# A change to a kernel

A Trainium2 kernel in raw Bass. Each change is traced through the code before it is run; then its result is given, and at the end why.

## The inputs

From the reference program:

~~~python
kernel_name = 'mk_adaln_ffn_d1_seqx_r8_1b8680'
~~~

The reference program's inputs, by name, type and shape:

~~~text
x: float32 [128, 32, 512]
itok_B_0_23: int32 [128]
L0_cond_W: float32 [512, 512]
L0_cond_b: float32 [512]
L0_cond_lora_As: float32 [32, 512, 16]
L0_cond_lora_Bs: float32 [32, 16, 512]
L0_ffn_qweight_gu: uint32 [64, 2752]
L0_ffn_qzeros_gu: uint32 [4, 344]
L0_ffn_scales_gu: float32 [4, 2752]
L0_ffn_g_idx_gu: int32 [512]
L0_ffn_qweight_down: uint32 [172, 512]
L0_ffn_qzeros_down: uint32 [10, 64]
L0_ffn_scales_down: float32 [10, 512]
L0_ffn_g_idx_down: int32 [1376]
~~~

## The kernel

This version passes the check below. Parts that the changes do not touch are left out, as marked.

~~~python
from contextlib import ExitStack
import concourse.bass as bass
from concourse import mybir
F32 = mybir.dt.float32
F32R = mybir.dt.float32r
BF16 = mybir.dt.bfloat16
I32 = mybir.dt.int32
U32 = mybir.dt.uint32
ALU = mybir.AluOpType
ACT = mybir.ActivationFunctionType
AX_X = mybir.AxisListType.X
P = 128
D = 512
KT = D // P
F = 1376
FT = -(-F // P)
# ... lines 17 to 19 left out
TN = 512
NT = TOKENS // TN
TILE_BATCHES = TN // T
LB = P // R
LN = LB * T
LG = TN // LN
LORA_SCALE = 2.0
NIBBLES = 8
GU_GROUPS = D // P
D_GROUPS = F // P
BANKS = 4
# ... lines 31 to 33 left out
EARLY = 6
SP_B = 4
LATE = 10
# ... lines 37 to 45 left out
def width(m):
    return min(P, F - m * P)
class BankOrder:
# ... lines 49 to 51 left out
    def add(self, part, names, repeats=1):
        assert repeats == 1 or len(names) % BANKS == 0
        places, uses, fills = {}, [0] * BANKS, 0
        for n, name in enumerate(names):
# ... lines 56 to 64 left out
    def bank(self, part, name):
        return self.parts[part][0][name][0]
    def filled(self, part, name, turn=0):
        places, fills, _ = self.parts[part]
        return turn * fills + places[name][1]
    def free(self, part, name, turn=0):
        places, _, uses = self.parts[part]
        bank, _, before = places[name]
        return turn * uses[bank] + before
    def taken(self, part, name, turn=0):
        return self.free(part, name, turn) + 1
def prologue_products():
    zero = [("zero", m, half) for m in range(FT) for half in range(2)]
    return zero[:2 * EARLY] + [("ranks",)] + zero[2 * EARLY:]
def tile_products(grouped, part):
    names = []
    for m in range(FT):
        if part == "first":
            names += [("down zero", m), ("down scale", m)]
        for g in range(GU_GROUPS if grouped else 1):
            names += [("gate", m, g), ("up", m, g)]
            if grouped and g < SCALED and (part != "first" or m >= 2):
                names.append(("down", m, g))
        if m == LORA_AT and part != "last":
            names.append(("ranks",))
# ... lines 90 to 98 left out
def additions(t, part, m):
    if m < 0:
        return FT * t - 2 if part != "first" else 0
    done = min(m + 1, 2) + max(m - 2, 0) + (m > RES_AT)
    return FT * t - 2 + done if part != "first" else max(done - 2, 0)
def bank_order(grouped):
    order = BankOrder()
    order.add("prologue", prologue_products())
# ... lines 107 to 109 left out
    order.add("first", tile_products(grouped, "first"))
# ... lines 111 to 113 left out
def adaln_ffn(nc, xT, slots, wcT, bias, lora_a, lora_b, q_gu, q_gu_tail, qz_gu, s_gu, s_gu_col,
              s_gu_col_tail, gidx_gu, q_d, qz_d, s_d, s_d_col, gidx_d, outT):
    with ExitStack() as ctx:
        def sb(name, shape, dt=F32):
            return ctx.enter_context(nc.sbuf_tensor(name, shape, dt))
        def sem(name):
            return ctx.enter_context(nc.semaphore(name))
        gu_w = sb("gu_w", [P, FT, 2, KT, P], F32R)
        d_hi = sb("d_hi", [P, FT, D], F32R)
        d_lo = sb("d_lo", [P, FT, D], F32R)
        wc_hi = sb("wc_hi", [P, KT, D], F32R)
        wc_lo = sb("wc_lo", [P, KT, D], F32R)
        x_in = sb("x_in", [P, KT, TN])
        x_hi = sb("x_hi", [P, KT, TN], F32R)
        x_lo = sb("x_lo", [P, KT, TN], F32R)
        res = sb("res", [P, KT, TN])
        y_hi = sb("y_hi", [P, KT, TN], F32R)
        y_lo = sb("y_lo", [P, KT, TN], F32R)
# ... lines 132 to 134 left out
        b_in = sb("b_in", [P, LG, D])
        b_hi = sb("b_hi", [P, LG, D], F32R)
        b_lo = sb("b_lo", [P, LG, D], F32R)
        mask = sb("mask", [P, LB, T], BF16)
        ranks = sb("ranks", [P, TN])
        ranks_hi = sb("ranks_hi", [P, TN], F32R)
        ranks_lo = sb("ranks_lo", [P, TN], F32R)
        acc = sb("acc", [P, 2, 2, TN])
        h_hi = sb("h_hi", [P, 2, TN], F32R)
        h_lo = sb("h_lo", [P, 2, TN], F32R)
        q_d_sb = sb("q_d_sb", [P, D_SLOTS, D], U32)
        q_gu_sb = sb("q_gu_sb", [P, 2, KT * P], U32)
        w_new = sb("w_new", [P, D_SLOTS, D])
        member = sb("member", [PARTS, D + F], BF16)
        scratch = sb("scratch", [P, F])
        z_d = sb("z_d", [D_GROUPS, D], BF16)
        s_d_parts = sb("s_d_parts", [PARTS, D], BF16)
        s_col = sb("s_col", [P, FT, 2, GU_GROUPS])
        s_d_col_sb = sb("s_d_col_sb", [P, SCALED, D_GROUPS])
        bias_sb = sb("bias_sb", [P, KT])
# ... lines 155 to 170 stand in the diff
        scale_rest = spare[2].bitcast(BF16)[0:PARTS, 0:D]
        s_gu_parts = spare[1].bitcast(BF16)[0:PARTS, 0:P]
        z_gu = scratch[0:GU_GROUPS, :].bitcast(BF16)
        unit = [scratch[:, j * TN:(j + 1) * TN] for j in range(SCALED)]
        early_sum = [q_gu_sb[:, j, :].bitcast(F32) for j in range(SCALED)]
        ring = ctx.enter_context(nc.psum_tensor("ring", [P, BANKS, TN], F32))
        down_ps = ctx.enter_context(nc.psum_tensor("down_ps", [P, KT, TN], F32))
        wc_in = [(q_gu_sb, q_d_sb)[k // 2][:, k % 2, :].bitcast(F32) for k in range(KT)]
        q_buffers = [buffer.rearrange("p a n -> p (a n)").bitcast(U32)
                     for buffer in (q_gu_sb, w_new, acc[:, 0], q_d_sb)]
        slots_loaded = sem("slots_loaded")
        gidx_gu_loaded = sem("gidx_gu_loaded")
        gidx_d_loaded = sem("gidx_d_loaded")
        qz_gu_loaded = sem("qz_gu_loaded")
        qz_d_loaded = sem("qz_d_loaded")
        s_d_loaded = sem("s_d_loaded")
        columns_loaded = sem("columns_loaded")
        wc_loaded = [sem(f"wc_loaded{k}") for k in range(KT)]
        x0_loaded = [sem(f"x0_loaded{k}") for k in range(KT)]
        x_loaded = sem("x_loaded")
        a_loaded = sem("a_loaded")
        b_loaded = sem("b_loaded")
        q_loaded = [sem(f"q_loaded{i}") for i in range(Q_SLOTS + 1)]
        qd_loaded = [sem(f"qd_loaded{i}") for i in range(D_SLOTS)]
        s_gu_loaded = sem("s_gu_loaded")
        added = [sem(f"added{j}") for j in range(SCALED)]
        w_moved = sem("w_moved")
# ... lines 198 to 203 stand in the diff
        dve_step = sem("dve_step")
        member_gu_made = sem("member_gu_made")
        member_d_made = sem("member_d_made")
        form_known = sem("form_known")
        zero_unpacked = sem("zero_unpacked")
        z_gu_made = sem("z_gu_made")
        z_d_made = sem("z_d_made")
        s_d_made = sem("s_d_made")
        s_gu_made = sem("s_gu_made")
        wc_hi_made = sem("wc_hi_made")
        wc_lo_made = sem("wc_lo_made")
        d_hi_made = sem("d_hi_made")
        d_lo_made = sem("d_lo_made")
        x_hi_made = sem("x_hi_made")
# ... lines 218 to 227 left out
        silu_made = sem("silu_made")
        h_made = sem("h_made")
# ... lines 230 to 235 left out
        taken = [sem(f"taken{b}") for b in range(BANKS)]
        SUMS = {True: range(SCALED, KT), False: range(KT)}
        STORES = {True: KT - SCALED + 1, False: KT}
        orders = {form: bank_order(form) for form in (True, False)}
        def in_both_forms(engine, run):
            engine.wait_ge(form_known, 1)
            odd = engine.value_load(odd_rows_i[0:1, 0:1], min_val=0, max_val=D)
            with engine.If(odd < 1):
# ... lines 244 to 246 left out
        def all_tiles(engine, run):
            run(0, "first", 0)
# ... lines 249 to 251 left out
        def columns_of(half, m):
            return slice(half * F + m * P, half * F + m * P + width(m))
        def q_place(part, m):
            if part == "prologue":
# ... lines 256 to 258 left out
        def words(part, m):
            return q_buffers[q_place(part, m)[0]][:, 0:2 * KT * width(m)]
# ... lines 261 to 275 left out
        def make_member(engine, settle, columns, groups, made):
            idx, wrap = gidx_float[:, columns], member[:, columns]
            settle(engine.tensor_copy(idx, gidx_sb[:, columns]))
            settle(engine.tensor_scalar(wrap, idx, 0.0, float(groups), ALU.is_lt, ALU.mult))
            settle(engine.tensor_tensor(idx, idx, wrap, ALU.add))
            settle(engine.tensor_scalar(idx, idx, 0.0, float(groups - 1), ALU.max, ALU.min))
            engine.tensor_scalar(member[:, columns], idx, group[0:PARTS, 0:1], None,
                                 ALU.is_equal).then_inc(made, 1)
        def side_by_side(ap, m):
            return ap.rearrange("p (k n) -> p k n", n=P)[:, :, 0:width(m)]
# ... lines 286 to 291 left out
        def _(sp):
            def load_x(t):
                sp.wait_ge(res_made, t)
                sp.dma_start(x_in[:], xT[:, bass.ds(t * TN, TN)].rearrange("(k p) n -> p k n", p=P)
# ... lines 296 to 301 left out
            def load_q(part, m):
                src = q_gu[m] if m < FT - 1 else q_gu_tail
                sp.dma_start(words(part, m),
                             src.unsqueeze(1).to_broadcast([P // NIBBLES, NIBBLES, src.shape[-1]])
                             ).then_inc(q_loaded[q_place(part, m)[0]], 16)
            def wait_taken(order, part, name):
                sp.wait_ge(taken[order.bank(part, name)], order.taken(part, name))
            def load_q_down(grouped, order, m):
                if m == 0 and not grouped:
                    wait_taken(order, "weights", ("zero", FT - 1, 1))
                if m >= D_SLOTS:
                    wait_taken(order, "first", ("down zero", m - D_SLOTS))
                rows = width(m) // NIBBLES
                src = q_d[m * P // NIBBLES:m * P // NIBBLES + rows, :]
                sp.dma_start(q_d_sb[0:width(m), m % D_SLOTS, :],
                             src.unsqueeze(1).to_broadcast([rows, NIBBLES, D])
# ... lines 318 to 323 stand in the diff
                if k == 0:
                    sp.dma_start(qz_gu_sb, qz_gu).then_inc(qz_gu_loaded, 16)
# ... lines 326 to 331 stand in the diff
                for _ in range(between):
                    b = next(batches)
                    gather_a(sp, b, slot_of(sp, 0, b))
                if m == 0:
                    sp.wait_ge(wc_lo_made, 2)
                elif m == 2:
                    sp.wait_ge(z_gu_made, NIBBLES)
                elif m >= Q_SLOTS:
                    wait_taken(orders[True], "prologue", ("zero", m - Q_SLOTS, 1))
                load_q("prologue", m)
            for m in range(EARLY, FT):
                b = TILE_BATCHES - SP_B + m - EARLY
                if b < TILE_BATCHES:
                    gather_b(sp, b, slot_of(sp, 0, b))
                if m == EARLY:
                    for part in (HI, MID, LO):
                        sp.dma_start(scale_in[part:part + D_GROUPS, :], s_d).then_inc(s_d_loaded, 16)
                    sp.dma_start(bias_sb[:], bias).then_inc(columns_loaded, 16)
                wait_taken(orders[True], "prologue", ("zero", m - Q_SLOTS, 1))
                load_q("prologue", m)
            sp.dma_start(s_d_col_sb[:], s_d_col).then_inc(columns_loaded, 16)
            sp.dma_start(s_col[:, 0:FT - 1, :, :], s_gu_col).then_inc(columns_loaded, 16)
            sp.dma_start(s_col[0:width(FT - 1), FT - 1, :, :], s_gu_col_tail).then_inc(columns_loaded, 16)
            def tiles(grouped):
                order, split_from = orders[grouped], SUMS[grouped][0] * P
                if not grouped:
                    for m in range(FT):
                        if m == 0:
                            wait_taken(order, "prologue", ("zero", (FT - 1) // Q_SLOTS * Q_SLOTS, 1))
# ... lines 361 to 363 left out
                        for half in range(2):
# ... lines 365 to 369 left out
                            for part in (HI, MID, LO):
                                sp.dma_start(scale_in[part:part + GU_GROUPS, 0:width(m)],
                                             s_gu[:, columns_of(half, m)]).then_inc(s_gu_loaded, 16)
                            wait_taken(order, "weights", ("scale", m, half))
                            sp.dma_start(gu_w[:, m, half, :, 0:width(m)].bitcast(F32),
                                         w_new[:, 0, 0:KT * width(m)].rearrange(
                                             "p (k n) -> p k n", k=KT)).then_inc(w_moved, 16)
                def store(t):
                    sums, tokens = SUMS[grouped], bass.ds(t * TN, TN)
# ... lines 379 to 383 left out
                    for i, j in enumerate(sums):
                        sp.wait_ge(out_made, len(sums) * t + i + 1)
                        sp.dma_start(outT[j * P:(j + 1) * P, tokens], res[:, j, :]).then_inc(out_stored, 16)
                def tile(t, part, turn):
                    if part == "first":
# ... lines 389 to 398 left out
                        if part == "loop":
                            sp.wait_ge(a_lo_made, LG * (t + 1))
                            sp.wait_ge(b_lo_made, t + 1)
                            gather(t + 1, range(GATHER_FIRST))
                        store(t - 1)
                        if part == "loop":
                            gather(t + 1, range(GATHER_FIRST, TILE_BATCHES))
                            load_x(t + 1)
                    if part == "last":
                        store(t)
                all_tiles(sp, tile)
                sp.wait_ge(out_stored, 16 * STORES[grouped] * NT)
            in_both_forms(sp, tiles)
        @block.gpsimd
# ... lines 413 to 425 stand in the diff
                               pattern=[[-R, LB], [0, T]], channel_multiplier=1).then_inc(mask_made, 1)
            pool.wait_ge(mask_made, 2)
            pool.affine_select(out=mask[:], in_=mask[:], compare_op=ALU.is_ge, fill=0.0, base=R - 1,
                               pattern=[[R, LB], [0, T]], channel_multiplier=-1).then_inc(mask_made, 1)
            steps = [0]
            def settle(instruction):
                steps[0] += 1
                instruction.then_inc(pool_step, 1)
                pool.wait_ge(pool_step, steps[0])
            pool.wait_ge(constants_made, 1)
            pool.wait_ge(gidx_d_loaded, 16)
            make_member(pool, settle, slice(D, D + F), D_GROUPS, member_d_made)
            def a_low(t):
                for g in range(LG):
                    pool.wait_ge(adapters_hi_made, (LG + 1) * t + g + 1)
                    pool.tensor_tensor(by_rank(a_lo[:, g]), by_slot(g), by_rank(a_hi[:, g].bitcast(F32)),
                                       ALU.subtract).then_inc(a_lo_made, 1)
            def b_low(t):
                pool.wait_ge(adapters_hi_made, (LG + 1) * (t + 1))
                pool.tensor_tensor(b_lo[:], b_in[:], b_hi[:].bitcast(F32),
                                   ALU.subtract).then_inc(b_lo_made, 1)
            def ranks_low(t):
                pool.wait_ge(ranks_hi_made, t + 1)
                pool.tensor_tensor(ranks_lo[:], ranks[:], ranks_hi[:].bitcast(F32),
                                   ALU.subtract).then_inc(ranks_lo_made, 1)
            a_low(0)
# ... lines 452 to 457 stand in the diff
                    pool.tensor_tensor(h_lo[0:n, m % 2], acc[0:n, m % 2, 1], h_hi[0:n, m % 2].bitcast(F32),
                                       ALU.subtract).then_inc(h_lo_made, 1)
                def add(t, part, turn, m, j):
                    sum_so_far = early_sum[j] if 2 < m <= RES_AT else res[:, j, :]
                    before = additions(t, part, m - 1) + (m == RES_AT + 1)
                    if not (isinstance(before, int) and before == 0):
                        pool.wait_ge(added[j], before)
                    bank = order.bank(part, ("down", m, j))
                    pool.wait_ge(taken[bank], order.taken(part, ("down", m, j), turn))
                    pool.tensor_tensor(sum_so_far, sum_so_far, unit[j], ALU.add).then_inc(added[j], 1)
                def add_early(t, part, j):
                    pool.wait_ge(added[j], additions(t, part, RES_AT))
                    pool.wait_ge(res_made, t + 1)
                    pool.tensor_tensor(res[:, j, :], res[:, j, :], early_sum[j],
                                       ALU.add).then_inc(added[j], 1)
                def tile(t, part, turn):
                    for m in range(FT):
                        if m >= 1:
                            h_low(t, m - 1)
                        if grouped and m != 2 and (part != "first" or m > 2):
                            for j in range(SCALED):
                                if m == RES_AT + 1:
                                    add_early(t, part, j)
                                add(t, part, turn, m, j)
                        if part == "first":
                            n = width(m)
                            pool.wait_ge(d_hi_made, m + 1)
                            pool.tensor_tensor(d_lo[0:n, m, split_from:], w_new[0:n, m % D_SLOTS, split_from:],
                                               d_hi[0:n, m, split_from:].bitcast(F32),
                                               ALU.subtract).then_inc(d_lo_made, 1)
# ... lines 488 to 493 stand in the diff
                    if grouped and part == "last":
                        for m in (FT, FT + 1):
                            for j in range(SCALED):
                                add(t, part, turn, m, j)
                all_tiles(pool, tile)
            in_both_forms(pool, tiles)
        @block.scalar
        def _(act):
            def a_high(t):
                act.wait_ge(a_loaded, 16 * TILE_BATCHES * (t + 1))
                for g in range(LG):
                    act.activation(by_rank(a_hi[:, g]), by_slot(g), ACT.Copy).then_inc(adapters_hi_made, 1)
            def b_high(t):
                act.wait_ge(b_loaded, 16 * TILE_BATCHES * (t + 1))
                act.activation(b_hi[:], b_in[:], ACT.Copy).then_inc(adapters_hi_made, 1)
            def ranks_high(order, part, turn, t):
                bank = order.bank(part, ("ranks",))
                act.wait_ge(taken[bank], order.taken(part, ("ranks",), turn))
                act.activation(ranks_hi[:], ranks[:], ACT.Copy).then_inc(ranks_hi_made, 1)
# ... lines 513 to 523 left out
            for n in range(NIBBLES):
                act.wait_ge(zero_unpacked, n + 1)
                act.activation(z_gu[:, n:2 * F:NIBBLES],
                               spare[n % 3].bitcast(U32)[0:GU_GROUPS, 0:2 * F // NIBBLES],
# ... lines 528 to 534 left out
            ranks_high(orders[True], "prologue", 0, 0)
# ... lines 536 to 539 left out
            def tiles(grouped):
                order, split_from = orders[grouped], SUMS[grouped][0] * P
                def start_group(t, part, turn, m, half):
                    name = (("gate", "up")[half], m, 0)
                    bank, n = order.bank(part, name), width(m)
                    act.wait_ge(filled, order.filled(part, name, turn))
                    act.activation(acc[0:n, m % 2, half], ring[0:n, bank, :], ACT.Copy,
                                   scale=s_col[0:n, m, half, 0:1]).then_inc(taken[bank], 1)
                def take_unit(t, part, turn, m, j):
                    name, h_tile = ("down", m, j), h_tile_of(part, m)
                    bank, group = order.bank(part, name), min(h_tile, D_GROUPS - 1)
# ... lines 551 to 554 left out
                    act.activation(early_sum[j] if m == 2 else unit[j], ring[:, bank, :], ACT.Copy,
                                   scale=s_d_col_sb[:, j, group:group + 1]).then_inc(taken[bank], 1)
                def acc_free(t, part, m):
                    if m >= 2:
                        act.wait_ge(h_lo_made, FT * t + m - 1)
                    elif part != "first":
                        act.wait_ge(h_lo_made, FT * t)
                def silu(t, part, turn, m):
                    a = acc[0:width(m), m % 2, 0]
                    if grouped:
                        name = ("gate", m, GU_GROUPS - 1)
                        act.wait_ge(taken[order.bank(part, name)], order.taken(part, name, turn))
                        act.activation(a, a, ACT.Silu).then_inc(silu_made, 1)
                    else:
# ... lines 569 to 571 left out
                        act.activation(a, ring[0:width(m), bank, :], ACT.Silu).then_inc(taken[bank], 1)
                def h_high(t, part, turn, m):
                    n = width(m)
                    if grouped:
                        act.wait_ge(h_made, FT * t + m + 1)
                    else:
                        name = ("up", m, 0)
                        act.wait_ge(taken[order.bank(part, name)], order.taken(part, name, turn))
                    if m >= 2:
                        act.wait_ge(h_used, (FT - 1) * t + m - 1)
                    elif part != "first":
# ... lines 583 to 586 left out
                    act.activation(h_hi[0:n, m % 2], acc[0:n, m % 2, 1], ACT.Copy).then_inc(h_hi_made, 1)
                def copy_residual(t, part):
                    act.wait_ge(x_lo_made, KT * (t + 1))
                    if part == "first":
                        act.wait_ge(form_known, 1)
# ... lines 592 to 596 left out
                def tile(t, part, turn):
                    for m in range(FT):
                        acc_free(t, part, m)
                        if grouped:
                            for half in range(2):
                                start_group(t, part, turn, m, half)
                            if part != "first" or m >= 2:
# ... lines 604 to 606 left out
                        if grouped and (part != "first" or m >= 2):
                            for j in range(1, SCALED):
                                take_unit(t, part, turn, m, j)
                        if part == "first":
                            n, name = width(m), ("down scale", m)
                            act.wait_ge(taken[order.bank(part, name)], order.taken(part, name))
# ... lines 613 to 636 left out
        def _(dve):
            steps = [0]
            def settle(instruction):
                steps[0] += 1
                instruction.then_inc(dve_step, 1)
                dve.wait_ge(dve_step, steps[0])
            def split_scale(parts, made):
                n = parts.shape[-1]
                rest, s = scale_rest[:, 0:n], scale_in[:, 0:n]
                settle(dve.tensor_copy(parts, s))
                settle(dve.tensor_tensor(s, s, parts, ALU.subtract))
                settle(dve.tensor_copy(rest, s))
                settle(dve.tensor_copy(parts[MID:LO], rest[MID:LO]))
                settle(dve.tensor_tensor(s, s, rest, ALU.subtract))
                dve.tensor_copy(parts[LO:PARTS], s[LO:PARTS]).then_inc(made, 1)
            def unpack(q):
                settle(dve.tensor_scalar(q, q, shift[0:q.shape[0], 0:1], 15,
# ... lines 654 to 661 left out
            def zero_weights(m):
                order, part = orders[True], "prologue"
                unpack_gate_up(part, m)
                for half in range(2):
                    bank = order.bank(part, ("zero", m, half))
                    dve.wait_ge(filled, order.filled(part, ("zero", m, half)))
                    dve.tensor_tensor(gu_w[:, m, half, :, 0:width(m)], by_half(words(part, m))[:, half],
                                      side_by_side(ring[:, bank, :], m),
                                      ALU.subtract).then_inc(taken[bank], 1)
            def take_ranks(order, part, turn, t):
                bank = order.bank(part, ("ranks",))
                if part != "prologue":
                    dve.wait_ge(ranks_lo_made, t)
                dve.wait_ge(filled, order.filled(part, ("ranks",), turn))
                for g in range(LG):
                    r = dve.tensor_tensor(ranks[:, g * LN:(g + 1) * LN], ring[:, bank, g * LN:(g + 1) * LN],
                                          mask[:].rearrange("p b t -> p (b t)"), ALU.mult)
                r.then_inc(taken[bank], 1)
            def y_rest(t, j, product):
                dve.wait_ge(y_hi_made, KT * t + j + 1)
                return dve.scalar_tensor_tensor(y_lo[:, j, :], product, bias_sb[:, j:j + 1],
                                                y_hi[:, j, :].bitcast(F32), ALU.add, ALU.subtract)
            def cond_low(order, part, turn, t, j):
                bank = order.bank(part, ("cond", j))
                y_rest(t, j, ring[:, bank, :]).then_inc(taken[bank], 1)
            dve.wait_ge(indices_made, 1)
            settle(dve.tensor_scalar(column[:, 0:1], column[:, 0:1], 31, None, ALU.bitwise_and))
            dve.tensor_copy(group[:], column[:, 0:1])
            dve.tensor_scalar(shift[:], column[:, 1:2].bitcast(U32), 4 * (NIBBLES - 1), None,
                              ALU.bitwise_and).then_inc(constants_made, 1)
# ... lines 692 to 703 stand in the diff
                    dve.wait_ge(z_gu_made, n - 2)
                dve.tensor_scalar(spare[n % 3].bitcast(U32)[0:GU_GROUPS, 0:2 * F // NIBBLES],
                                  qz_gu_sb, 4 * n, 15, ALU.logical_shift_right,
                                  ALU.bitwise_and).then_inc(zero_unpacked, 1)
            dve.wait_ge(z_gu_made, NIBBLES)
            for m in range(EARLY):
                zero_weights(m)
            dve.wait_ge(qz_d_loaded, 16)
            z_columns = z_d_tmp.rearrange("g (c n) -> g c n", n=NIBBLES)
            for n in range(NIBBLES):
                z = dve.tensor_scalar(z_columns[:, :, n], qz_d_sb, 4 * n, 15, ALU.logical_shift_right,
                                      ALU.bitwise_and)
            settle(z)
            dve.tensor_scalar(z_d[:], z_d_tmp, 1.0, None, ALU.add).then_inc(z_d_made, 1)
# ... lines 718 to 736 stand in the diff
            dve.wait_ge(adapters_hi_made, LG + 1)
            dve.tensor_tensor(b_lo[:], b_in[:], b_hi[:].bitcast(F32), ALU.subtract).then_inc(b_lo_made, 1)
            for m in range(EARLY + 1, LATE):
                zero_weights(m)
            dve.wait_ge(columns_loaded, 64)
            for j in range(KT):
                y_rest(0, j, down_ps[:, j, :]).then_inc(y0_made, 1)
            for m in range(LATE, FT):
                zero_weights(m)
            before_forms = steps[0]
            def tiles(grouped):
                order, split_from = orders[grouped], SUMS[grouped][0] * P
                steps[0] = before_forms
                if not grouped:
                    for m in range(FT):
                        n = width(m)
                        unpack_gate_up("weights", m)
                        for half in range(2):
# ... lines 755 to 762 left out
                            dve.tensor_tensor(w, by_half(words("weights", m))[:, half],
                                              side_by_side(ring[:, zero, :], m),
                                              ALU.subtract).then_inc(taken[zero], 1)
                            scale = order.bank("weights", ("scale", m, half))
                            dve.wait_ge(taken[zero], order.taken("weights", ("zero", m, half)))
                            dve.wait_ge(filled, order.filled("weights", ("scale", m, half)))
                            dve.tensor_tensor(w, w, side_by_side(ring[:, scale, :], m),
                                              ALU.mult).then_inc(taken[scale], 1)
                def down_weights(m):
                    n = width(m)
                    zero, scale = [order.bank("first", (what, m)) for what in ("down zero", "down scale")]
# ... lines 774 to 780 left out
                    dve.wait_ge(filled, order.filled("first", ("down zero", m)))
# ... lines 782 to 785 left out
                    dve.tensor_tensor(w, q, ring[0:n, zero, split_from:],
                                      ALU.subtract).then_inc(taken[zero], 1)
                    dve.wait_ge(taken[zero], order.taken("first", ("down zero", m)))
                    dve.wait_ge(filled, order.filled("first", ("down scale", m)))
                    dve.tensor_tensor(w, w, ring[0:n, scale, split_from:],
                                      ALU.mult).then_inc(taken[scale], 1)
                def add_group(part, turn, m, half, g):
                    what, n = ("gate", "up")[half], width(m)
                    bank, last = order.bank(part, (what, m, g)), order.bank(part, (what, m, g - 1))
                    a = acc[0:n, m % 2, half]
                    dve.wait_ge(taken[last], order.taken(part, (what, m, g - 1), turn))
                    dve.wait_ge(filled, order.filled(part, (what, m, g), turn))
                    dve.scalar_tensor_tensor(a, ring[0:n, bank, :], s_col[0:n, m, half, g:g + 1], a,
                                             ALU.mult, ALU.add).then_inc(taken[bank], 1)
                def product(part, turn, m):
                    n = width(m)
                    gate, up = [order.bank(part, (what, m, 0)) for what in ("gate", "up")]
                    dve.wait_ge(taken[gate], order.taken(part, ("gate", m, 0), turn))
                    dve.wait_ge(filled, order.filled(part, ("up", m, 0), turn))
                    dve.tensor_tensor(acc[0:n, m % 2, 1], acc[0:n, m % 2, 0], ring[0:n, up, :],
                                      ALU.mult).then_inc(taken[up], 1)
                def scaled_product(t, part, turn, m):
                    a = acc[0:width(m), m % 2]
                    name = ("up", m, GU_GROUPS - 1)
                    dve.wait_ge(silu_made, FT * t + m + 1)
                    dve.wait_ge(taken[order.bank(part, name)], order.taken(part, name, turn))
                    dve.tensor_tensor(a[:, 1], a[:, 0], a[:, 1], ALU.mult).then_inc(h_made, 1)
                def output(t, j):
                    sums = SUMS[grouped]
                    if j == sums[0]:
                        dve.wait_ge(res_made, t + 1)
                    dve.wait_ge(down_filled, len(sums) * t + j - sums[0] + 1)
                    dve.tensor_tensor(res[:, j, :], res[:, j, :], down_ps[:, j, :],
# ... lines 819 to 825 stand in the diff
                        if grouped:
                            for g in range(1, GU_GROUPS):
                                for half in range(2):
                                    add_group(part, turn, m, half, g)
                                j = (m - 1) * (GU_GROUPS - 1) + g - 1
                                if part != "first" and m >= 1 and j in SUMS[True]:
                                    output(t - 1, j)
                        else:
                            product(part, turn, m)
                            if part != "first" and m == 1:
                                for j in range(KT):
                                    output(t - 1, j)
                        for k in split_of(part, m):
                            dve.wait_ge(x_hi_made, KT * (t + 1) + k + 1)
# ... lines 840 to 846 stand in the diff
                            cond_low(order, part, turn, t + 1, j)
                    else:
                        for j in SUMS[grouped]:
                            output(t, j)
                all_tiles(dve, tile)
            in_both_forms(dve, tiles)
        @block.tensor
        def _(pe):
            def wait_free(order, part, name, turn=0):
                bank, before = order.bank(part, name), order.free(part, name, turn)
                if not (isinstance(before, int) and before == 0):
                    pe.wait_ge(taken[bank], before)
                return bank
            def split_product(out, w_hi, w_lo, v_hi, v_lo, start, stop):
# ... lines 861 to 863 left out
            def ranks_product(order, part, turn, t):
                bank = wait_free(order, part, ("ranks",), turn)
                pe.wait_ge(x_lo_made, KT * (t + 1))
                for g in range(LG):
                    pe.wait_ge(a_lo_made, LG * t + g + 1)
                    tokens = slice(g * LN, (g + 1) * LN)
# ... lines 870 to 873 left out
            def adapter_product(out, j):
                columns = slice(j * P, (j + 1) * P)
                for g in range(LG):
                    tokens = slice(g * LN, (g + 1) * LN)
                    split_product(out[:, tokens], b_hi[:, g, columns], b_lo[:, g, columns],
                                  ranks_hi[:, tokens], ranks_lo[:, tokens], False, False)
            def cond_product(order, part, turn, t, j):
                bank = wait_free(order, part, ("cond", j), turn)
                columns = slice(j * P, (j + 1) * P)
# ... lines 883 to 891 left out
            def zero_product(order, part, m, half):
                bank = wait_free(order, part, ("zero", m, half))
                for k in range(KT):
                    mm = pe.matmul(ring[:, bank, k * P:k * P + width(m)],
                                   member[0:GU_GROUPS, k * P:(k + 1) * P], z_gu[:, columns_of(half, m)],
                                   start=True, stop=True)
                mm.then_inc(filled, 1)
# ... lines 899 to 901 left out
            for k in range(KT):
                if k == KT - 1:
                    pe.wait_ge(member_gu_made, 1)
                    pe.wait_ge(z_gu_made, NIBBLES)
                    for m in range(2):
                        for half in range(2):
                            zero_product(orders[True], "prologue", m, half)
                pe.wait_ge(wc_lo_made, k + 1)
                for j in range(KT):
                    w = wc_hi[:, k, j * P:(j + 1) * P]
                    pe.matmul(down_ps[:, j, :], w, x_hi[:, k, :], start=(k == 0), stop=False)
                    pe.matmul(down_ps[:, j, :], w, x_lo[:, k, :], start=False, stop=False)
                    if k < KT - 1:
                        wc_lo_product(j, k, False)
            for m in range(2, EARLY):
# ... lines 917 to 931 stand in the diff
                order, split_from = orders[grouped], SUMS[grouped][0] * P
                pe.wait_ge(y0_made, KT)
                if not grouped:
                    for m in range(FT):
                        for half in range(2):
                            zero_product(order, "weights", m, half)
                            bank = wait_free(order, "weights", ("scale", m, half))
                            pe.wait_ge(s_gu_made, 2 * m + half + 1)
                            for k in range(KT):
                                mm = pe.matmul(ring[:, bank, k * P:k * P + width(m)],
                                               member[:, k * P:(k + 1) * P], s_gu_parts[:, 0:width(m)],
                                               start=True, stop=True)
                            mm.then_inc(filled, 1)
                    pe.wait_ge(w_moved, 16 * 2 * FT)
                def down_weight_products(m):
                    rows = slice(D + m * P, D + m * P + width(m))
                    bank = wait_free(order, "first", ("down zero", m))
                    if m == 0:
                        pe.wait_ge(member_d_made, 1)
                        pe.wait_ge(s_d_made, 1)
                    pe.matmul(ring[0:width(m), bank, :], member[0:D_GROUPS, rows], z_d[:],
                              start=True, stop=True).then_inc(filled, 1)
                    bank = wait_free(order, "first", ("down scale", m))
                    pe.matmul(ring[0:width(m), bank, split_from:], member[:, rows], s_d_parts[:, split_from:],
                              start=True, stop=True).then_inc(filled, 1)
                def group_product(part, turn, m, half, g):
                    name, n = (("gate", "up")[half], m, g), width(m)
# ... lines 959 to 963 left out
                def general_product(part, turn, m, half):
                    name, n = (("gate", "up")[half], m, 0), width(m)
# ... lines 966 to 973 left out
                def down_product(t, part, turn, step, js):
                    m, sums = h_tile_of(part, step), SUMS[grouped]
                    of_tile, n = (t if step >= 2 else t - 1), width(m)
                    final = step in (1, FT + 1)
                    if js[0] == 0:
                        pe.wait_ge(h_lo_made, FT * of_tile + m + 1)
                        if part == "first":
                            pe.wait_ge(d_lo_made, m + 1)
                    for j in js:
                        columns = slice(j * P, (j + 1) * P)
# ... lines 984 to 990 left out
                        if m == 0 and part != "first":
# ... lines 992 to 998 left out
                def tile(t, part, turn):
                    for m in range(FT):
                        if part == "first":
                            down_weight_products(m)
                            if grouped:
                                for half in range(2):
                                    name = ("zero", m, half)
                                    pe.wait_ge(taken[order.bank("prologue", name)],
                                               order.taken("prologue", name))
                        if grouped:
                            for g in range(GU_GROUPS):
                                for half in range(2):
                                    group_product(part, turn, m, half, g)
                                if part != "first" or m >= 2:
                                    down_product(t, part, turn, m, [g])
                        else:
                            for half in range(2):
                                general_product(part, turn, m, half)
                            if part != "first" or m >= 2:
# ... lines 1018 to 1020 left out
                    if part != "last":
                        for j in range(KT):
                            cond_product(order, part, turn, t + 1, j)
                        if part == "first":
                            pe.wait_ge(d_lo_made, FT)
                        if not grouped:
                            for j in range(KT):
                                name = ("cond", j)
                                pe.wait_ge(taken[order.bank(part, name)], order.taken(part, name, turn))
# ... lines 1030 to 1034 left out
def kernel(**inputs):
# ... lines 1036 to 1040 left out
    q_gu = a["L0_ffn_qweight_gu"].reshape(KT, P // NIBBLES, 2, F).transpose(1, 2, 0, 3)
    s_gu = a["L0_ffn_scales_gu"].reshape(GU_GROUPS, 2, F)
    arrays = {
        "xT": a["x"].reshape(TOKENS, D).T,
# ... lines 1045 to 1050 left out
        "q_gu": q_gu[..., :full].reshape(P // NIBBLES, 2, KT, FT - 1, P).transpose(3, 0, 1, 2, 4).reshape(
            FT - 1, P // NIBBLES, 2 * KT * P),
        "q_gu_tail": q_gu[..., full:].reshape(P // NIBBLES, -1),
        "qz_gu": a["L0_ffn_qzeros_gu"],
        "s_gu": a["L0_ffn_scales_gu"],
        "s_gu_col": s_gu[..., :full].reshape(GU_GROUPS, 2, FT - 1, P).transpose(3, 2, 1, 0),
        "s_gu_col_tail": s_gu[..., full:].transpose(2, 1, 0),
        "gidx_gu": a["L0_ffn_g_idx_gu"].reshape(1, D),
# ... lines 1059 to 1061 left out
        "s_d_col": a["L0_ffn_scales_down"].reshape(D_GROUPS, KT, P)[:, :SCALED].transpose(2, 1, 0),
        "gidx_d": a["L0_ffn_g_idx_down"].reshape(1, F),
# ... lines 1064 to 1068 left out
    out = nc.dram_tensor("outT", (D, TOKENS), F32, kind="ExternalOutput").ap()
# ... lines 1070 to 1072 left out
    return np.ascontiguousarray(outT.T).reshape(BATCHES, T, D)
~~~

## The check

Each version is built for the chip and then run in the instruction-level simulator with its race detector on. The run must end, and the outputs must be finite and agree with the reference within bounds. A version can fail by a data race, a semaphore race, a deadlock, NaN or inf, wrong values, a read of memory that it has not written, or a refusal by the build. The simulator fills memory that was never written with NaN and refuses most reads of bytes that still belong to an earlier tile.

## Change 1, to the kernel above

~~~diff
--- before.py
+++ after.py
@@ -155,16 +155,17 @@
         shift = sb("shift", [P, 1], U32)
         group = sb("group", [P, 1])
         slots_sb = sb("slots_sb", [1, BATCHES], I32)
-        odd_rows = sb("odd_rows", [1, 1])
+        odd = sb("odd", [P, 1])
         odd_rows_i = sb("odd_rows_i", [1, 1], I32)
         column = sb("column", [P, 2], I32)
         gidx_sb = res[:].rearrange("p k n -> p (k n)").bitcast(I32)[0:PARTS, 0:D + F]
         gidx_float = gidx_sb.bitcast(F32)
         qz_gu_sb = ranks[0:GU_GROUPS, 0:2 * F // NIBBLES].bitcast(U32)
-        qz_d_sb = ranks[0:D_GROUPS, TN - 2 * D // NIBBLES:TN - D // NIBBLES].bitcast(U32)
-        extremes, due = [ranks[0:1, i:i + 2 * (GU_GROUPS + FT)].rearrange("o (a m) -> o a m", a=2)
-                         for i in (2 * F // NIBBLES, TN - 2 * (GU_GROUPS + FT))]
-        extremes_due = due.bitcast(I32)
+        qz_d_sb = ranks[0:D_GROUPS, TN - 3 * D // NIBBLES:TN - 2 * D // NIBBLES].bitcast(U32)
+        FIRST_ROW, ROWS = 32, 65
+        gidx_rows = ranks[:, 0:P].bitcast(I32)
+        gu_rows, d_rows, last_rows = slice(32, 32 + GU_GROUPS), slice(64, 64 + FT - 1), slice(96, 97)
+        odd_row = ranks[0:1, TN - ROWS:TN]
         spare = [acc[:, i // 2, i % 2, :] for i in range(4)]
         z_d_tmp = spare[2].bitcast(U32)[0:D_GROUPS, :]
         scale_in = spare[3][0:PARTS, :]
@@ -198,6 +199,10 @@
         out_stored = sem("out_stored")
         scale_in_cleared = sem("scale_in_cleared")
         indices_made = sem("indices_made")
+        odd_cleared = sem("odd_cleared")
+        gidx_rows_loaded = sem("gidx_rows_loaded")
+        odd_made = sem("odd_made")
+        odd_moved = sem("odd_moved")
         constants_made = sem("constants_made")
         pool_step = sem("pool_step")
         mask_made = sem("mask_made")
@@ -318,6 +323,12 @@
                              ).then_inc(qd_loaded[m % D_SLOTS], 16)
             sp.dma_start(slots_sb[:], slots).then_inc(slots_loaded, 16)
             sp.dma_start(gidx_sb[:, 0:D], gidx_gu.to_broadcast([PARTS, D])).then_inc(gidx_gu_loaded, 16)
+            sp.dma_start(gidx_rows[gu_rows], gidx_gu.rearrange("o (m p) -> (o m) p", p=P)
+                         ).then_inc(gidx_rows_loaded, 16)
+            sp.dma_start(gidx_rows[d_rows], gidx_d[:, 0:(FT - 1) * P].rearrange("o (m p) -> (o m) p", p=P)
+                         ).then_inc(gidx_rows_loaded, 16)
+            sp.dma_start(gidx_rows[last_rows, 0:width(FT - 1)], gidx_d[:, (FT - 1) * P:F]
+                         ).then_inc(gidx_rows_loaded, 16)
             for k in range(KT):
                 sp.dma_start(x_in[:, k, :], xT[k * P:(k + 1) * P, 0:TN]).then_inc(x0_loaded[k], 16)
                 sp.dma_start(wc_in[k], wcT[k * P:(k + 1) * P, :]).then_inc(wc_loaded[k], 16)
@@ -326,6 +337,8 @@
             sp.dma_start(gidx_sb[:, D:D + F], gidx_d.to_broadcast([PARTS, F])).then_inc(gidx_d_loaded, 16)
             sp.dma_start(qz_d_sb, qz_d).then_inc(qz_d_loaded, 16)
             sp.wait_ge(scale_in_cleared, 1)
+            sp.wait_ge(odd_made, 1)
+            sp.dma_start(odd_row, odd[FIRST_ROW:FIRST_ROW + ROWS, 0:1]).then_inc(odd_moved, 16)
             sp.wait_ge(slots_loaded, 16)
             batches = iter(range(TILE_BATCHES))
             for m, between in enumerate((3, 1, 6, 3, 2, 1)):
@@ -413,13 +426,8 @@
         def _(pool):
             pool.memset(scale_in, 0.0).then_inc(scale_in_cleared, 1)
             pool.iota(column[:, 0:1], [[0, 1]], base=0, channel_multiplier=1)
-            pool.iota(column[:, 1:2], [[0, 1]], base=0, channel_multiplier=4)
-            pool.iota(extremes_due[:, :, 0:GU_GROUPS], [[0, 2], [1, GU_GROUPS]], base=0,
-                      channel_multiplier=0)
-            pool.iota(extremes_due[:, :, GU_GROUPS:GU_GROUPS + D_GROUPS], [[0, 2], [1, D_GROUPS]], base=0,
-                      channel_multiplier=0)
-            pool.iota(extremes_due[:, :, GU_GROUPS + D_GROUPS:], [[0, 2], [1, 1]], base=D_GROUPS - 1,
-                      channel_multiplier=0).then_inc(indices_made, 1)
+            pool.iota(column[:, 1:2], [[0, 1]], base=0, channel_multiplier=4).then_inc(indices_made, 1)
+            pool.memset(odd[:], 0.0).then_inc(odd_cleared, 1)
             pool.memset(mask[:], LORA_SCALE).then_inc(mask_made, 1)
             pool.wait_ge(mask_made, 1)
             pool.affine_select(out=mask[:], in_=mask[:], compare_op=ALU.is_ge, fill=0.0, base=0,
@@ -452,6 +460,11 @@
             ranks_low(0)
             def tiles(grouped):
                 order, split_from = orders[grouped], SUMS[grouped][0] * P
+                def first_product(m):
+                    a, name = acc[0:width(m), m % 2], ("up", m, GU_GROUPS - 1)
+                    pool.wait_ge(silu_made, m + 1)
+                    pool.wait_ge(taken[order.bank("first", name)], order.taken("first", name))
+                    pool.tensor_tensor(a[:, 1], a[:, 0], a[:, 1], ALU.mult).then_inc(h_made, 1)
                 def h_low(t, m):
                     n = width(m)
                     pool.wait_ge(h_hi_made, FT * t + m + 1)
@@ -488,6 +501,8 @@
                         if part != "last" and m == GATHER_SPLIT_AT:
                             a_low(t + 1)
                             b_low(t + 1)
+                        if grouped and part == "first":
+                            first_product(m)
                         if part != "last" and m == LORA_AT:
                             ranks_low(t + 1)
                     h_low(t, FT - 1)
@@ -692,12 +707,27 @@
             dve.wait_ge(constants_made, 1)
             dve.wait_ge(gidx_gu_loaded, 16)
             make_member(dve, settle, slice(0, D), GU_GROUPS, member_gu_made)
+            dve.wait_ge(gidx_rows_loaded, 48)
+            dve.wait_ge(odd_cleared, 1)
+            equal = gidx_rows.bitcast(F32)
+            for rows in (gu_rows, d_rows):
+                dve.tensor_scalar(equal[rows], gidx_rows[rows], group[rows, 0:1], None, ALU.not_equal)
+            settle(dve.tensor_scalar(equal[last_rows, 0:width(FT - 1)],
+                                     gidx_rows[last_rows, 0:width(FT - 1)], float(D_GROUPS - 1), None,
+                                     ALU.is_lt))
+            for rows in (gu_rows, d_rows):
+                dve.reduce_sum(odd[rows], equal[rows], axis=AX_X)
+            dve.reduce_sum(odd[last_rows], equal[last_rows, 0:width(FT - 1)],
+                           axis=AX_X).then_inc(odd_made, 1)
             for k in range(KT):
                 dve.wait_ge(x_hi_made, k + 1)
                 x_low(k)
                 dve.wait_ge(wc_hi_made, k + 1)
                 dve.tensor_tensor(wc_lo[:, k, :], wc_in[k], wc_hi[:, k, :].bitcast(F32),
                                   ALU.subtract).then_inc(wc_lo_made, 1)
+            dve.wait_ge(odd_moved, 16)
+            settle(dve.reduce_sum(odd[0:1], odd_row, axis=AX_X))
+            dve.tensor_copy(odd_rows_i[:], odd[0:1]).then_inc(form_known, 1)
             dve.wait_ge(qz_gu_loaded, 16)
             for n in range(NIBBLES):
                 if n >= 3:
@@ -718,19 +748,6 @@
             dve.wait_ge(z_d_made, 1)
             dve.wait_ge(s_d_loaded, 48)
             split_scale(s_d_parts[:], s_d_made)
-            dve.wait_ge(member_gu_made, 1)
-            dve.wait_ge(member_d_made, 1)
-            for i, extreme in enumerate((ALU.max, ALU.min)):
-                place = 0
-                for start, tiles_of, rows in ((0, KT, P), (D, FT - 1, P), (D + (FT - 1) * P, 1, width(FT - 1))):
-                    e = dve.tensor_reduce(extremes[:, i, place:place + tiles_of],
-                                          gidx_float[0:1, start:start + tiles_of * rows].rearrange(
-                                              "o (m p) -> o m p", p=rows), AX_X, extreme)
-                    place += tiles_of
-            settle(e)
-            settle(dve.tensor_tensor(extremes, extremes, extremes_due, ALU.not_equal))
-            settle(dve.reduce_sum(odd_rows[:], extremes.rearrange("o a m -> o (a m)"), axis=AX_X))
-            dve.tensor_copy(odd_rows_i[:], odd_rows[:]).then_inc(form_known, 1)
             dve.wait_ge(mask_made, 3)
             take_ranks(orders[True], "prologue", 0, 0)
             zero_weights(EARLY)
@@ -819,7 +836,7 @@
                                       ALU.add).then_inc(out_made, 1)
                 def tile(t, part, turn):
                     for m in range(FT):
-                        if grouped and m >= 1:
+                        if grouped and m >= 1 and part != "first":
                             scaled_product(t, part, turn, m - 1)
                         if part == "first":
                             down_weights(m)
@@ -840,7 +857,7 @@
                             x_low(k)
                         if part != "last" and m == LORA_AT:
                             take_ranks(order, part, turn, t + 1)
-                    if grouped:
+                    if grouped and part != "first":
                         scaled_product(t, part, turn, FT - 1)
                     if part != "last":
                         for j in range(KT):
@@ -917,15 +934,14 @@
                 for half in range(2):
                     zero_product(orders[True], "prologue", m, half)
             ranks_product(orders[True], "prologue", 0, 0)
-            for m in range(EARLY, LATE):
-                for half in range(2):
-                    zero_product(orders[True], "prologue", m, half)
+            for half in range(2):
+                zero_product(orders[True], "prologue", EARLY, half)
             pe.wait_ge(ranks_lo_made, 1)
             pe.wait_ge(b_lo_made, 1)
             for j in range(KT):
                 adapter_product(down_ps[:, j, :], j)
                 wc_lo_product(j, KT - 1, True).then_inc(cond0_filled, 1)
-            for m in range(LATE, FT):
+            for m in range(EARLY + 1, FT):
                 for half in range(2):
                     zero_product(orders[True], "prologue", m, half)
             def tiles(grouped):
~~~

### Trace

1. Hunks in order.
 - Buffers: `odd_rows` becomes `odd` [P,1]; `qz_d_sb` moves inside `ranks`; `gidx_rows`, `odd_row` and the row slices become views of `ranks`; `extremes` and `due` go.
 - Semaphores: four new, `odd_cleared`, `gidx_rows_loaded`, `odd_made`, `odd_moved`.
 - SP head: three loads into `gidx_rows`.
 - SP: wait on `odd_made`, then a DMA of `odd[32:97]` into `odd_row`.
 - Pool: the iotas into `extremes_due` go; a memset of `odd` comes in.
 - Pool: `first_product(m)` is defined and called in the first tile.
 - DVE: the odd-row test is rewritten and moved earlier, `form_known` with it; the old block goes, with its waits on `member_gu_made` and `member_d_made`.
 - DVE: `scaled_product` is skipped in the first tile.
 - PE: zero products after EARLY are issued after the adapter products.

2. Layout of `ranks`, [P, 512] fp32. The constants are D=512, F=1376, NIBBLES=8, TN=512, FT=11, GU_GROUPS=4, D_GROUPS=10.
 - `qz_gu_sb = ranks[0:GU_GROUPS, 0:2 * F // NIBBLES]`: 2752//8 = 344, so partitions 0-3, columns 0:344.
 - Old `qz_d_sb`: 512-128 to 512-64, partitions 0-9, columns 384:448.
 - New `qz_d_sb`: `TN - 3 * D // NIBBLES` is 512 - 1536//8 = 320, up to 512-128 = 384. So partitions 0-9, columns 320:384.
 - `odd_row`: partition 0, columns 447:512.
 - `gidx_rows`: columns 0:128, loaded on partitions 32-35, 64-73 and 96.
 The old place would have met `odd_row` at column 447 of partition 0, and the move avoids that. The new place shares columns 320:344 on partitions 0-3 with `qz_gu_sb`: 24 words on each of four partitions.

3. Does anything separate the two in time? Writers: SP issues `sp.dma_start(qz_gu_sb, qz_gu).then_inc(qz_gu_loaded, 16)` in the k == 0 trip. After the loop it issues `sp.dma_start(qz_d_sb, qz_d).then_inc(qz_d_loaded, 16)`. Between them stand further x_in and wc_in loads and the gidx_d load, with no `wait_ge`. The Trainium skill's DMA page says two DMAs on one queue are not ordered in their writes and that only the completion semaphore orders them. So two writes to the same 96 words are unordered.

4. Is the reader at least ahead of the second write? DVE does `dve.wait_ge(qz_gu_loaded, 16)`, then eight `tensor_scalar` instructions reading all of `qz_gu_sb`, n = 0..7. SP's qz_d load waits for none of these; `z_gu_made` is first waited on at m == 2 of the q loads, later on SP. Before the read DVE has waited on `odd_moved`, whose DMA SP issued after the qz_d DMA, but the completion of a later DMA says nothing of an earlier one's. `dve.wait_ge(qz_d_loaded, 16)` comes only after the eight unpacks. So the read of columns 320:344 races with the qz_d write.

5. What would the values be? The qz_d load is short and issued early, while DVE first goes through the splits of x and wc and the odd_row round trip. So qz_d's words would probably be there when the gate/up zeros are unpacked: words 320..343 hold columns 2560..2751 of the 2752, the tail of the up half, in all four groups. If qz_gu landed last instead, `z_d` would take wrong zeros for groups 0-3. Either way data is lost, since both contents are needed.

6. Are the other views of `ranks` sound? `gidx_rows` starts at partition 32 and shares no partition with the qz views. `odd_row` starts at column 447, past 384. The first write of `ranks[:]` by `take_ranks` is later on DVE, after `odd_moved` and after the unpacks. These close.

7. Row test. `group` is the partition number & 31, so partitions 32-35 give 0-3 and 64-73 give 0-9. The last row uses 96 columns and the constant 9. The memset of `odd` is covered by `dve.wait_ge(odd_cleared, 1)`. The reduces follow the settle on the last compare, and DVE is a strict FIFO, so the two earlier compares are complete as well. The transfer reads `odd[32:97]` after `odd_made`; writing `odd[0:1]` afterwards touches another partition. The chain is sound.

8. The earlier `form_known`. It used to follow `member_d_made`; `copy_residual` overwrites `res`, which holds `gidx_sb`, after `act.wait_ge(form_known, 1)`. Can ACT now pass Pool's `make_member` over D:D+F? In the grouped first tile ACT's `start_group` waits on `filled`. PE reaches those products only past `down_weight_products(0)`, which waits on `member_d_made`, and past `ranks_lo_made`, raised by Pool later still. That covers a call inside the tile; the call's own place is left out, so nothing more is claimed.

9. `first_product` on Pool. It waits for `silu_made` m+1 and the last up group. ACT's silu itself waits for DVE's `add_group`. `h_low(m-1)` needs `h_made` from the previous `first_product`, already issued. There is no printed cycle. All operands are in SBUF, which Pool may read.

10. PE's moved zero products keep the bank order zero 0-5, ranks, zero 6 onward. DVE takes EARLY before b_lo and EARLY+1 after it, so no cycle appears.

11. Weighing: the overlap at columns 320:344 is certain from the constants, and no wait lies between the two writes. A race detector should report it first, as write against write or as DVE read against DMA write. Wrong values are the consequence if it were not reported. The forecast is a data race.

Verdict before the run: it fails with a data race (chance of passing: 4 in 100).

### Result

The version failed with a data race.

~~~text
RaceCondition: Single-core race (core 0)
WRITE(ranks) without proper synchronization with prior op WRITE(ranks) that updates qz_gu_loaded to 16, but this WRITE only waited on qz_gu_loaded >= 0. Both are SDMA packets (numbered per (queue, engine) ring, over the whole run, in the order their producers registered them): prior is packets on HWDGE queue of SP (qSPDynamicHW) engines 0,1,2,3 (#7 on engine 0); current is packets on HWDGE queue of SP (qSPDynamicHW) engines 0,1,2,3,4,5,6,7,8,9 (#15 on engine 0): same ring (engine 0), but no packet from #7 up to (not including) #15 carries DMB or WB, and a bit on the later packet itself orders  [cut]
Prior Instruction I-59 :  SP DMACopy out=[dt.uint32@ranks_set:[[512, 4], [1, 344]]] in=[dt.uint32@qz_gu_set:[[344, 4], [1, 344]]] queue=qSPDynamicHW mode=Copy oob_is_err=True cce_op=AluOpType.bypass single_packet=False ant_dge_precooked=True  update:S[qz_gu_loaded]+=16
Current Instruction I-67 :  SP DMACopy out=[dt.uint32@ranks_set+320:[[512, 10], [1, 64]]] in=[dt.uint32@qz_d_set:[[64, 10], [1, 64]]] queue=qSPDynamicHW mode=Copy oob_is_err=True cce_op=AluOpType.bypass single_packet=False ant_dge_precooked=True  update:S[qz_d_loaded]+=16
~~~

## Trying a fix

Steps 2 to 4 found this: I-59 is the `qz_gu_sb` load, 344 words on 4 partitions; I-67 is the `qz_d_sb` load at `ranks_set+320`, 64 words on 10. The cut message reports write against write. `qz_d_sb` needs columns from 344 up to at most 447.

~~~diff
--- before.py
+++ after.py
@@ -162,5 +162,5 @@
         gidx_float = gidx_sb.bitcast(F32)
         qz_gu_sb = ranks[0:GU_GROUPS, 0:2 * F // NIBBLES].bitcast(U32)
-        qz_d_sb = ranks[0:D_GROUPS, TN - 3 * D // NIBBLES:TN - 2 * D // NIBBLES].bitcast(U32)
+        qz_d_sb = ranks[0:D_GROUPS, 2 * F // NIBBLES:(2 * F + D) // NIBBLES].bitcast(U32)
         FIRST_ROW, ROWS = 32, 65
         gidx_rows = ranks[:, 0:P].bitcast(I32)
~~~

The new view is columns 344:408, still 64 words wide: it starts where `qz_gu_sb` ends and stops before `odd_row` at 447, while `gidx_rows` keeps to partitions 32 and up. No wait or count changes. The remaining risk is a hidden second fault, chiefly the earlier `form_known` letting `copy_residual`, whose call is left out, reach `res` before Pool's `make_member` is done. The printed waits make that unlikely. Chance of passing: 86 in 100.

The patched version passed the check.

The pass confirms that the two loads no longer meet and that nothing the first fault hid fails the check; it was not run on a chip. The patch cures the fault by giving each view its own columns, adds no wait and gives up no part of the change. The doubt about `copy_residual`, a guess at left-out lines, did not come true in the check. The printed code shows no other place to mend.

## Why change 1 failed

The deciding rule is on the Trainium skill's DMA page: two DMAs on the same queue and engine are not ordered in their writes; only the completion semaphore orders them. Before the change no wait was needed, since `qz_d_sb` stood at columns 384:448, clear of `qz_gu_sb`.

A chip would be harmed too: both contents are read later. A mere ordering wait between the two loads would not save both.

The trace in hindsight. The forecast was right. Steps 2 and 3 decided it, and both hold.

Step 4's second race, the unpack against the `qz_d` load, rests on the same overlap. The run stopped at the write pair and did not report it, and in the patched version the columns are disjoint. Step 4's sentence that the completion of a later DMA says nothing of an earlier one's is too broad. By the Trainium skill's DMA page each engine's semaphore increment lands only after that engine's earlier writes. By its rule for choosing engines the 65-element `odd_row` transfer uses 13 engines, and these include the 10 of the `qz_d` load. On a chip `odd_moved` at 16 would then mean that the `qz_d` words have landed before the unpack, which would read them in place of the gate/up zeros unless the `qz_gu` write landed last. The fault stays either way, since the columns are shared. Step 5's likely landing order is a guess and was not run. Step 8 left the place of the `copy_residual` call open because lines are left out. The patched version keeps the code of steps 7 to 10, so the check accepts it.

To carry over. When a view of a shared scratch buffer is moved to make room for a new one, compute its column and partition range against every other view alive at that time, not only the one it was moved away from. Two loads on one DMA queue do not order their writes.
